# A change to a kernel

A Trainium2 kernel in raw Bass. Each change is traced through the code before it is run; then its result is given, and at the end why.

## The inputs

From the reference program:

~~~python
kernel_name = 'mk_gnn_preln_d4_gnn_r32_5a5eee'
~~~

The reference program's inputs, by name, type and shape:

~~~text
x: float32 [50000, 128]
src: int32 [50000]
dst: int32 [50000]
edge_weight: float32 [50000]
L0_gnn_W1: float32 [128, 128]
L0_gnn_b1: float32 [128]
L0_gnn_W2: float32 [128, 128]
L0_gnn_b2: float32 [128]
L1_gnn_W: float32 [128, 256]
L1_gnn_b: float32 [128]
L2_gnn_W_self1: float32 [128, 256]
L2_gnn_W_neigh1: float32 [128, 256]
L2_gnn_b1: float32 [256]
L2_gnn_W_self2: float32 [256, 128]
L2_gnn_W_neigh2: float32 [256, 128]
L2_gnn_b2: float32 [128]
L3_gnn_We1: float32 [257, 128]
L3_gnn_be1: float32 [128]
L3_gnn_We2: float32 [128, 128]
L3_gnn_be2: float32 [128]
L3_gnn_Wu1: float32 [256, 128]
L3_gnn_bu1: float32 [128]
L3_gnn_Wu2: float32 [128, 128]
L3_gnn_bu2: float32 [128]
L3_gnn_gamma: float32 [128]
L3_gnn_beta: float32 [128]
~~~

## The kernel

This version passes the check below. Parts that the changes do not touch are left out, as marked.

~~~python
from contextlib import ExitStack
import concourse.bass as bass
from concourse import mybir
F32 = mybir.dt.float32
F16 = mybir.dt.float16
I32 = mybir.dt.int32
ALU = mybir.AluOpType
ACT = mybir.ActivationFunctionType
ds = bass.ds
P = 128
NODES = 50000
EDGES = 50000
BLOCKS = 392
# ... lines 14 to 26 left out
Q4 = 4
# ... lines 28 to 33 left out
W4 = Q4 * P
# ... lines 35 to 37 left out
class Chain:
# ... lines 39 to 46 left out
    def mark(self, ins):
        ins.then_inc(self.sem, 1)
        if self.i is None:
            self.done += 1
            return self.done
        self.k += 1
        return self.i, self.per, self.done - self.first * self.per + self.k
# ... lines 54 to 57 left out
    def after(self, mark):
        if not isinstance(mark, int):
            mark = mark[0] * mark[1] + mark[2]
        self.eng.wait_ge(self.sem, mark)
    def link(self, ins):
        self.after(self.mark(ins))
def staggered(eng, parts, chain=None, links=0):
    most = max(lag for lag, _ in parts)
    first = max(1, (most + 3) // 2)
    first += (TURNS - first) % 2
    for n in range(2 * first):
        for lag, do in parts:
            if n >= lag:
                do(*divmod(n - lag, 2))
    with eng.Fori(first, TURNS - 1, 2) as i:
        if chain:
            chain.turn(i, 2 * links, first)
        for b in range(4):
            for lag, do in parts:
                back, parity = divmod(b - lag, 2)
                do(i + back, parity)
        if chain:
            chain.over(TURNS)
    for n in range(GROUPS, GROUPS + most):
        for lag, do in parts:
            if n - lag < GROUPS:
                do(*divmod(n - lag, 2))
def program(nc, a, out):
    with ExitStack() as ctx, ExitStack() as early:
        def sb(name, shape, dt=F32):
            return ctx.enter_context(nc.sbuf_tensor(name, shape, dt))
        def tmp(name, shape, dt=F32):
            return early.enter_context(nc.sbuf_tensor(name, shape, dt))
        def sem(name):
            return ctx.enter_context(nc.semaphore(name))
# ... lines 93 to 99 left out
        x_rank = dram("x_by_rank", [GROUPS, P, W4])
        states = {d: dram(f"state{d}", [GROUPS, P, W4]) for d in (2, 3, 4, 5)}
        h3_d = dram("h3_turned", [GROUPS, P, W4])
        h5_d = dram("h5_turned", [GROUPS, P, W4])
        e_d = dram("messages", [(TILES + US) * P, P])
        deg_row = dram("deg_row", [BLOCKS, P])
        steps_d = dram("message_steps", [1, WINS, STEPW], I32)
        def rows(t, g):
            return t.rearrange("(g j p) d -> g p j d", j=Q4, p=P)[g]
        def q(t):
            return t.rearrange("p (j d) -> p j d", j=Q4)
        def four(t):
# ... lines 112 to 118 stand in the diff
        tab_p = sb("tab_p", [1, WINS, STEPW], I32)
        tab_a = sb("tab_a", [1, WINS, 4], I32)
        tab_w = sb("tab_w", [1, GROUPS + 6], I32); tab_s = sb("tab_s", [1, BLOCKS], I32); tab_t0 = sb("tab_t0", [1, WINS + 2], I32)
        six = [sb(f"six{k}", [P, 8 * GC], I32) for k in range(2)]
        dix = [sb(f"dix{k}", [P, 8 * GC], I32) for k in range(2)]
        w1 = sb("w1", [P, P]); w2 = sb("w2", [P, P]); wlT = sb("wlT", [P, 2, P])
        w31 = sb("w31", [P, 2, 2 * P])
        ws1, wn1 = w31[:, 0, :], w31[:, 1, :]
        w42 = sb("w42", [P, 2, 2, P])
        we1 = sb("we1", [P, 2, P])
        wu1 = sb("wu1", [P, 2, P]); wu2 = sb("wu2", [P, P])
        b1col = sb("b1col", [P, 2]); bu1col = sb("bu1col", [P, 1])
        b1bc = sb("b1bc", [P, P]); we1c = sb("we1c", [P, P])
        wm = sb("wm", [P, P]); cm = sb("cm", [1, P])
        b2bc = sb("b2bc", [P, P]); gam = sb("gam", [P, P]); bet = sb("bet", [P, P]); lbbc = sb("lbbc", [P, P])
        sb2bc = sb("sb2bc", [P, P]); be1bc = sb("be1bc", [P, P]); bu2bc = sb("bu2bc", [P, P])
        XZ = sb("XZ", [P, 4, W4]); XB = XZ[:, 0:2, :]; Z = XZ[:, 2:4, :]; HO = sb("HO", [P, 2, W4]); HT = sb("HT", [P, 2, W4])
        T12 = sb("T12", [P, 2, 2, W4]); T1 = T12[:, :, 0, :]; T2 = T12[:, :, 1, :]; src2T = sb("src2T", [P, TILES], I32)
        MV = sb("MV", [P, 2, Q4, 2]); ST = sb("ST", [P, 2, Q4, 6]); SC = sb("SC", [P, 2, Q4]); BI = sb("BI", [P, 2, Q4]); SD = sb("SD", [P, 2, Q4]); epsc = sb("epsc", [P, 1])
        src_o = tmp("src_o", [P, TILES], I32); dst_o = tmp("dst_o", [P, TILES], I32); ew_o = tmp("ew_o", [P, TILES])
        iota_i = tmp("iota_i", [P, STEPS], I32); iota_h = tmp("iota_h", [P, BLOCKS], F16)
        upper = tmp("upper", [P, P]); upper_h = tmp("upper_h", [P, P], F16)
        lower_h = tmp("lower_h", [P, P], F16); ones_h = tmp("ones_h", [P, P], F16)
# ... lines 142 to 145 left out
        oh_lo = tmp("oh_lo", [P, 4, P], F16); oh_hi = tmp("oh_hi", [P, 4, BLOCKS], F16)
        sg_lo = tmp("sg_lo", [P, 4, P], F16); edge4 = tmp("edge4", [P, TILES, 4], I32)
        steps_c = tmp("steps_c", [P, BLOCKS]); steps_d2 = tmp("steps_d2", [P, BLOCKS]); dmat = tmp("dmat", [P, P])
        oh_bk = tmp("oh_bk", [P, 2 * CH, BLOCKS], F16)
        junk = tmp("junk", [P, 2, BLOCKS])
        deg = tmp("deg", [P, BLOCKS]); dego = tmp("dego", [P, BLOCKS]); degr = tmp("degr", [P, BLOCKS]); dclamp = tmp("dclamp", [P, BLOCKS])
# ... lines 152 to 156 left out
        dT = tmp("dT", [BC, 2, W4]); blkrep = tmp("blkrep", [BC, Q4, P]); nblk = tmp("nblk", [BC, Q4, P])
        dgT = tmp("dgT", [BC, W4])
# ... lines 159 to 165 left out
        m_f = tmp("m_f", [1, STEPS])
        posf = tmp("posf", [P, 2 * CH])
        pos_i = [tmp(f"pos_i{k}", [P, CH], I32) for k in range(2)]
        pack = [tmp(f"pack{k}", [P, CH, 4], I32) for k in range(2)]
        e_in = tmp("e_in", [BC, Q4, P * 4], I32); e_f = tmp("e_f", [BC, P]); e_dst = tmp("e_dst", [BC, Q4, P])
        sel = tmp("sel", [BC, 2, STEPS])
        wl = tmp("wl", [P, 2 * P]); we2 = tmp("we2", [P, P]); we2T = tmp("we2T", [P, P]); be2col = tmp("be2col", [P, 1])
# ... lines 173 to 178 stand in the diff
        H = sb("H", [P, 2, 2, W4])
        ES = sb("ES", [P, 2, W4])
        RB = [w42[0:1, :, :, :].rearrange("p h k d -> p (h k d)"), w31[0:1, :, :].rearrange("p h d -> p (h d)")]
        banks = ctx.enter_context(nc.psum_tensor("banks", [P, 8 * W4], F32))
        ps = [banks[:, k * W4:(k + 1) * W4] for k in range(8)]
        pt = ps[4]
        lanes_p, b1_p, b2_p, lb_p = (ps[7][:, k * P:(k + 1) * P] for k in range(4))
# ... lines 186 to 204 left out
        s_var = sem("variances_made"); s_sd = sem("deviations_made"); s_pre = sem("rows_prepared"); s_ho = sem("rows_normed"); s_tr = sem("rows_turned"); s_ht = sem("turned_copied")
# ... lines 206 to 212 left out
        ONE = {"pre": [1] * 7, "var": [1, 0, 1, 1, 0, 1, 1], "sd": [1, 0, 1, 1, 0, 1, 1], "ho": [1, 1, 1, 1, 0, 1, 0], "tr": [1] * 7, "ht": [1] * 7,
               "mm": [1, 1, 1, 0, 1, 1, 1], "t1": [1, 1, 1, 0, 1, 1, 0], "t2": [0, 0, 1, 0, 1, 1, 0],
# ... lines 215 to 217 left out
        def at(d, w):
            return GROUPS * sum(ONE[w][:d])
        def turns(d, w, i=0):
            return i * TURN[w][min(d, 6)] + TURNS * sum(TURN[w][:d])
        def need(eng, s, value):
            if not isinstance(value, int) or value > 0:
                eng.wait_ge(s, value)
# ... lines 225 to 233 left out
        def held(i, b):
            k = i % (AGR // 2)
            return AG[:, ds(k * (2 * W4) + b * W4, W4)]
        def rows_of(i, b):
            k = i % 2
            return XZ[:, :, :].rearrange("p k d -> p (k d)")[:, ds(k * (2 * W4) + b * W4, W4)]
        def by_vector(b):
            return CH - 1 - b
        def Z4(i, b):
            k = i % 2
            return H[:, :, :, :].rearrange("p k b d -> p (k b d)")[:, ds(k * (2 * W4) + b * W4, W4)]
        def half_of(d, b, k):
            if d == 4:
                return [ps[7 - 3 * h].rearrange("p (j k d) -> p j k d", j=2, k=2)[:, :, k, :] for h in range(2)]
            return [banks[:, 5 * W4:7 * W4].rearrange("p (j k d) -> p j k d", j=Q4, k=2)[:, :, k, :]]
# ... lines 249 to 251 left out
        def stand(eng):
            eng.sem_inc(paced, 1)
        @block.sync
        def _(sp):
# ... lines 256 to 263 left out
            loads = [
                (w1[:, :], a["L0_gnn_W1"]), (w2[:, :], a["L0_gnn_W2"]), (wl[:, :], a["L1_gnn_W"]),
# ... lines 266 to 289 left out
            def store0(i, b):
                sp.wait_ge(s_t1, 2 * i + b + 1)
                stand(sp)
                sp.dma_start(rows(tabs[0], 2 * i + b), q(T1[:, b, :])).then_inc(st[b], 16)
            def spots(g):
                return entries(sp, tab_s[0:1, ds(g * Q4, Q4)], Q4, (BLOCKS - 1) * P)
            sp.wait_ge(s_dgc, 1)
            sp.dma_start(deg_row.rearrange("(k c) p -> c k p", k=Q4), q(dgT[:, :])).then_inc(s_dr, 16)
            def by_rank(i, b):
                g = 2 * i + b
                for j, r in enumerate(spots(g)):
# ... lines 301 to 305 left out
                    sp.dma_start(q(x_rank[g])[:, j, :], a["x"][ds(r, P), :]).then_inc(sx[b], 16)
            staggered(sp, [(1, store0), (1, by_rank)])
# ... lines 308 to 315 left out
            def placed(d, table, buf, ready, done):
                def do(i, b):
                    g = 2 * i + b
                    sp.wait_ge(ready[0], g + (at(d, ready[1]) + 1))
                    stand(sp)
                    for j, r in enumerate(spots(g)):
                        sp.dma_start(table[ds(r, P), :], q(buf[:, b, :])[:, j, :]).then_inc(done[b], 16)
                return do
            def whole_rows(d, table, buf, ready, done):
                def do(i, b):
                    g = 2 * i + b
                    sp.wait_ge(ready[0], g + (at(d, ready[1]) + 1))
                    stand(sp)
                    sp.dma_start(table[g], Z4(i, b) if buf is H else buf[:, b, :]).then_inc(done[b], 16)
                return do
            def loaded(d, table, buf, free, done):
                def do(i, b):
                    g = 2 * i + b
                    need(sp, free[0], g + (at(d, free[1]) - 1))
                    stand(sp)
# ... lines 336 to 340 left out
            staggered(sp, [(0, placed(1, tabs[1], T1, (s_t1, "t1"), st))])
            for k in range(2):
                sp.wait_ge(sx[k], 64 * TURNS)
            def load2(i, b):
                g = 2 * i + b
                need(sp, s_row, g + (at(2, "row") - 1))
                stand(sp)
# ... lines 348 to 352 left out
            staggered(sp, [(1, load2), (5, placed(2, tabs[0], T1, (s_t1, "t1"), st)), (5, whole_rows(2, states[2], T2, (s_t2, "t2"), sv))])
            kept(2, "sv", sv)
            staggered(sp, [(3, placed(3, tabs[1], HO, (s_ho, "ho"), st)), (0, loaded(3, states[2], XB, (s_row, "row"), in_)),
                           (2, whole_rows(3, states[3], H, (s_var, "var"), sv))])
            def placed5(i, b):
                g = 2 * i + b
                sp.wait_ge(s_t1, g + (at(5, "t1") + 1))
                stand(sp)
                sp.wait_ge(s_t2, g + (at(5, "t2") + 1))
                stand(sp)
                for j, r in enumerate(spots(g)):
                    sp.dma_start(pairs.rearrange("(n k) d -> n k d", k=2)[ds(r, P), :, :], T12[:, b, :, j * P:(j + 1) * P]).then_inc(st[b], 16)
            kept(3, "sv", sv)
            kept(3, "sh", sh)
            staggered(sp, [(0, loaded(4, h3_d, Z, (s_mma, "mma"), in_)), (0, loaded(4, states[3], XB, (s_t2, "t2"), late)),
                           (2, whole_rows(4, states[4], T2, (s_t2, "t2"), sv)), (2, placed(4, tabs[0], T1, (s_t1, "t1"), st))])
            kept(4, "sv", sv)
            staggered(sp, [(0, loaded(5, states[4], XB, (s_row, "row"), in_)), (1, whole_rows(5, states[5], H, (s_var, "var"), sv)),
# ... lines 371 to 377 left out
            def store_edges(i, b):
                c = 2 * i + b
                sp.wait_ge(s_gl, c + 1)
                stand(sp)
                sp.dma_start(e_d.rearrange("(c t p) d -> c p t d", t=GC, p=P)[c], q(ES[:, b, :])).then_inc(est[b], 16)
            def load_edges(i, b):
                w = 2 * i + b
                for k in range(2):
                    if isinstance(w, int):
                        sp.wait_ge(est[k], 16 * min((w + 5 - k) // 2, TURNS))
                    else:
                        sp.wait_ge(est[k], i * 16 + 16 * ((b + 5 - k) // 2))
                        stand(sp)
                need(sp, win_done, w + (WINS * 5 - 1))
                stand(sp)
                t0 = entries(sp, tab_t0[0:1, ds(w, 1)], 1, (TILES - 1) * P)[0]
                sp.dma_start(M[:, (2 + b) * US:(3 + b) * US, :], e_d[ds(t0, US * P), :].rearrange("(t p) d -> p t d", p=P)).then_inc(etl[b], 16)
            def late6(i, b):
                g = 2 * i + b
                need(sp, s_fin, g - 1)
                stand(sp)
                sp.dma_start(XB[:, b, :], states[5][g]).then_inc(late[b], 16)
            def load6(i, b):
                g = 2 * i + b
                need(sp, s_mma, g + (at(6, "mma") - 1))
                stand(sp)
                sp.dma_start(H[:, b, 0, :], h5_d[g]).then_inc(in_[b], 16)
                sp.dma_start(RB[b], deg_row.rearrange("(g j) p -> g (j p)", j=Q4)[ds(g, 1), :]).then_inc(in_[b], 16)
            def store6(i, b):
                g = 2 * i + b
                sp.wait_ge(s_fin, g + 1)
                stand(sp)
                for j, r in enumerate(spots(g)):
# ... lines 411 to 415 left out
                    sp.dma_start(out[ds(r, P), :], q(T2[:, b, :])[:, j, :]).then_inc(st[b], 16)
            staggered(sp, [(LEADE + 3, load6), (0, store_edges), (5, load_edges), (LEADE + 5, late6), (LEADE + 7, store6)])
# ... lines 418 to 420 left out
        def _(pool):
# ... lines 422 to 440 left out
            with pool.Fori(0, CHUNKS // 2) as i:
                for b in range(2):
                    pool.wait_ge(s_pack[b], i + 1)
                    stand(pool)
# ... lines 445 to 452 left out
            def lists(turn, h, both):
                col = turn * (16 * GC) + h * (8 * GC)
                n = 8 * GC if not isinstance(turn, int) or turn < GROUPS // 16 else (GROUPS % 16) * GC
                last = nc.gpsimd.tensor_copy(six[h][:, 0:n], (src2T if both else srcT)[:, ds(col, n)])
                if both:
                    last = nc.gpsimd.tensor_copy(dix[h][:, 0:n], dstT[:, ds(col, n)])
                last.then_inc(idx_own, 1)
            def phase(ph, table):
# ... lines 461 to 473 left out
                def chunk(turn, c, free, between=None):
# ... lines 475 to 480 left out
                    stand(pool)
                    for j in range(GC):
                        gather(table, six[c // 8][:, (c % 8) * GC + j:(c % 8) * GC + j + 1], (c % per) * GC + j, chunk_in[c % per])
                    if edge:
                        if between is not None:
                            between()
                            stand(pool)
# ... lines 488 to 490 left out
                def once(turn, c):
# ... lines 492 to 495 left out
                    elif not isinstance(turn, int) or 16 * turn + c >= per:
                        if c % 8 == 0 or not vals:
                            vals[:] = entries(pool, tab_w[0:1, ds(turn * 16 + (c - 8), 8)], 8, WINS - 1)
# ... lines 499 to 523 left out
        def _(act):
            def copy(dst_, src_):
                return nc.scalar.activation(dst_, src_, ACT.Copy)
            def normed(d, src_):
                def do(i, b):
                    g = 2 * i + b
                    act.wait_ge(s_pre, g + (at(d, "pre") + 1))
                    need(act, s_tr, g + (at(d, "tr") - 1))
                    if d == 3:
                        need(act, st[b], turns(3, "st", i))
# ... lines 534 to 540 stand in the diff
                    last.then_inc(s_ho, 1)
                return do
            def deviations(d, free):
                def do(i, b):
                    g = 2 * i + b
                    act.wait_ge(s_var, g + (at(d, "var") + 1))
                    need(act, free[0], g + free[1] - 1)
                    stand(act)
                    nc.scalar.activation(SD[:, b, :], MV[:, b, :, 1], ACT.Sqrt, bias=epsc[:, 0:1]).then_inc(s_sd, 1)
                return do
            def turned(d):
                def do(i, b):
                    g = 2 * i + b
                    act.wait_ge(s_tr, g + (at(d, "tr") + 1))
                    if d in (4, 6):
                        need(act, s_mma, g + (at(d, "mma") - 1))
                    elif d != 3:
                        need(act, s_mm, g + (at(d, "mm") - 1))
                    if d in (3, 5):
                        need(act, sh[b], turns(d, "sh", i))
                    stand(act)
                    copy(HT[:, b, :], ps[3] if d == 0 else pt).then_inc(s_ht, 1)
                return do
            def turned_stored(d, table):
                def do(i, b):
                    g = 2 * i + b
                    act.wait_ge(s_ht, g + (at(d, "ht") + 1))
                    stand(act)
                    act.dma_start(table[g], HT[:, b, :]).then_inc(sh[b], 16)
                return do
            def product(d):
                def do(i, b):
                    g = 2 * i + b
                    act.wait_ge(s_mm, g + (at(d, "mm") + 1))
                    need(act, st[b], turns(d, "st", i))
                    stand(act)
                    from_ = [q(ps[6 + b] if d == 0 else ps[5 + b])] if d < 2 else half_of(d, b, 0)
                    for part, bank in zip(parts_of(d, T1[:, b, :]), from_):
                        last = copy(part, bank)
                    last.then_inc(s_t1, 1)
                return do
            def sums(ph):
                def do(i, b):
                    w = 2 * i + b
                    spot = entries(act, tab_a[0:1, ds(w, 1), :].rearrange("o w k -> o (w k)"), 4, AGR * W4)
                    spot[0:2] = [nc.s_assert_within(x, 0, 3 * W4, skip_runtime_bounds_check_because=why) for x in spot[0:2]]
                    act.wait_ge(win_done, w + (WINS * ph + 1))
                    used = "var" if ph + 1 in (2, 3, 5) else "pre"
                    need(act, s_var if used == "var" else s_pre, w + (at(ph + 1, used) - 2))
                    need(act, ev_act, w + WINS * ph)
                    stand(act)
                    copy(AG[:, ds(spot[2], W4)], banks[:, ds(spot[0], W4)]).then_inc(ev_first, 1)
                    copy(AG[:, ds(spot[3], W4)], banks[:, ds(spot[1], W4)]).then_inc(ev_act, 1)
                return do
            def signs(i, b):
                g = 2 * i + b
                for c in range(by_vector(b)):
                    col = g * CH + c
                    need(act, s_hist, col - 3)
                    stand(act)
                    nc.scalar.activation(sg_lo[:, c, :], iota_f[:, 0:P], ACT.Sign, bias=slo[:, ds(col, 1)])
                    nc.scalar.activation(sg_hi[:, c, :], iota_f[:, 0:BLOCKS], ACT.Sign, bias=shi[:, ds(col, 1)]).then_inc(s_sg, 1)
            act.wait_ge(s_sb, 1)
            staggered(act, [(0, signs)])
            act.wait_ge(s_clamp, 1)
            for t in (nsrc, nsr, ndr):
                last = nc.scalar.activation(t[:, :], t[:, :], ACT.Sqrt)
            last.then_inc(s_pow, 1)
            x_rows = a["x"][0:(GROUPS - 1) * W4].rearrange("(g j p) d -> g p j d", j=Q4, p=P)
            def rows0(i, b):
                g = 2 * i + b
                need(act, s_ho, g - 3)
                need(act, s_var, g - 1)
                stand(act)
                into = q(rows_of(i, b))
                if not isinstance(g, int) or g < GROUPS - 1:
                    for h in range(2):
                        act.dma_start(into[:, 2 * h:2 * h + 2, :], x_rows[g][:, 2 * h:2 * h + 2, :]).then_inc(in_[b], 16)
                    return
# ... lines 620 to 626 stand in the diff
            staggered(act, [(0, sums(0)), (2, turned(1)), (1, normed(1, Z)), (3, product(1))])
            settled(act, 1)
            staggered(act, [(4, normed(2, None)), (1, sums(1)), (4, turned(2)), (5, product(2)), (3, deviations(2, (s_pre, at(2, "pre"))))])
            settled(act, 2)
            staggered(act, [(1, sums(2)), (3, deviations(3, (s_pre, at(3, "pre")))), (5, turned(3)), (3, normed(3, None)), (5, turned_stored(3, h3_d))])
            def hidden4(i, b):
                g = 2 * i + b
                act.wait_ge(s_mma, g + (at(4, "mma") + 1))
                need(act, s_mm, g + (at(4, "mm") - 1))
                stand(act)
                nc.scalar.activation(H[:, b, 0, :], ps[5], ACT.Relu, bias=b1col[:, 0:1])
                nc.scalar.activation(H[:, b, 1, :], ps[6], ACT.Relu, bias=b1col[:, 1:2]).then_inc(s_hid, 1)
            settled(act, 3)
            staggered(act, [(5, product(4)), (0, sums(3)), (2, turned(4)), (3, hidden4)])
            settled(act, 4)
            staggered(act, [(4, normed(5, None)), (1, sums(4)), (5, product(5)), (4, turned(5)), (3, deviations(5, (s_pre, at(5, "pre")))), (4, turned_stored(5, h5_d))])
            def messages(i, b):
                c = 2 * i + b
                act.wait_ge(s_es, c + 1)
                stand(act)
                nc.scalar.activation(ES[:, b, :], ES[:, b, :], ACT.Gelu).then_inc(s_gl, 1)
            def hidden6(i, b):
                g = 2 * i + b
                act.wait_ge(s_mma, g + (at(6, "mma") + 1))
                need(act, s_mm, g + (at(6, "mm") - 1))
                stand(act)
                nc.scalar.activation(H[:, b, 1, :], ps[5], ACT.Gelu, bias=bu1col[:, 0:1]).then_inc(s_hid, 1)
            def copied6(i, b):
# ... lines 655 to 658 left out
                stand(act)
                copy(T1[:, b, :], held(i, b)).then_inc(s_pre, 1)
            settled(act, 5)
            staggered(act, [(1, messages), (LEADE + 5, hidden6), (LEADE + 2, copied6), (LEADE, sums(5)), (LEADE + 6, deviations(6, (s_fin, 0))), (LEADE + 3, turned(6))])
        @block.tensor
        def _(pe):
            mm = nc.tensor.matmul
# ... lines 666 to 671 left out
            mm(ps[7][:, 0:P], we2T[:, :], wu1[:, 1, :], start=True, stop=True)
            mm(ps[7][0:1, P:2 * P], be2col[:, :], wu1[:, 1, :], start=True, stop=True).then_inc(s_wt, 1)
            for k in (0, 1, 4):
                mm(ps[k][:, 0:BLOCKS], zero_h[:, 0:P], oh_bk[:, 0, :], start=True, stop=False, skip_group_check=True)
            def counted(i, b):
                g = 2 * i + b
                mine = by_vector(b)
                for c in range(CH):
                    pe.wait_ge(s_oh, g * CH + (c + 1))
                    mm(ps[1][:, 0:BLOCKS], oh_lo[:, c, :], oh_hi[:, c, :], start=False, stop=False, skip_group_check=True)
# ... lines 682 to 685 left out
                    mm(ps[0 if c < mine else 4][:, 0:BLOCKS], sg_lo[:, c, :], sg_hi[:, c, :], start=False, stop=False, skip_group_check=True).then_inc(s_hist, 1)
            staggered(pe, [(0, counted)])
            pe.wait_ge(s_const, 8)
            pe.wait_ge(s_deg, 1)
            mm(ps[5][:, 0:BLOCKS], dmat[:, :], steps_c[:, :], start=True, stop=True).then_inc(s_df, 1)
            pe.wait_ge(s_deg, 2)
            for k in range(Q4):
                last = mm(ps[2][0:BC, k:k + 1], deg[:, k * BC:(k + 1) * BC], ones[:, 0:1], start=True, stop=True)
# ... lines 694 to 700 left out
            for c in range(Q4):
                last = mm(ps[3][0:BC, c * BC:(c + 1) * BC], ones[0:BC, 0:BC], diag[:, c, :], start=(c == 0), stop=False, skip_group_check=True)
            last.then_inc(s_cr, 1)
            pe.wait_ge(s_pr, 1)
            for n in range(Q4):
                for k in range(Q4):
                    last = mm(ps[2][0:BC, 8 + 2 * n:10 + 2 * n], prec[:, k, n * BC:(n + 1) * BC], pair_in[:, k, :], start=(k == 0), stop=(k == Q4 - 1))
            last.then_inc(s_ro, 1)
            pe.wait_ge(s_diag, 1)
            for k in range(2):
                for c in range(Q4):
                    last = mm(ps[4 + k][:, c * BC:(c + 1) * BC], ones[0:BC, :], diag[:, c, :],
                              start=(c == 0), stop=False, skip_group_check=True)
# ... lines 714 to 716 left out
            for t in range(2):
                for k in range(Q4):
                    mm(ps[t][:, 0:BLOCKS], dT[:, t, k * P:(k + 1) * P], perm[:, k, :], start=(k == 0), stop=(k == Q4 - 1))
            for k in range(Q4):
                last = mm(ps[2][:, 0:BLOCKS], blkrep[:, k, :], perm[:, k, :], start=(k == 0), stop=(k == Q4 - 1))
# ... lines 722 to 726 left out
            def ranked(i, b):
                g = 2 * i + b
                for k in range(CH):
# ... lines 730 to 733 left out
                    mm(bank, ones_h[:, :], oh_bk[:, (c - 1) % (2 * CH), :], start=False, stop=False, skip_group_check=True)
                    mm(bank, lower_h[:, :], oh_bk[:, (c - 2) % (2 * CH), :], start=False, stop=False, skip_group_check=True)
                    mm(bank, upper_h[:, :], oh_bk[:, c, :], start=False, stop=False, skip_group_check=True).then_inc(s_rank, 1)
            def turn_rows(d, src_):
                def do(i, b):
                    g = 2 * i + b
                    if d in (4, 6):
                        pe.wait_ge(s_pre, g + (at(d, "pre") + 1))
                    else:
                        pe.wait_ge(s_ho, g + (at(d, "ho") + 1))
                    need(pe, s_ht, g + at(d, "ht"))
                    if d == 4:
                        need(pe, s_t1, g + (at(4, "t1") - 2))
                        need(pe, s_t2, g + (at(4, "t2") - 2))
                    for j in range(Q4):
                        last = nc.tensor.transpose(q(ps[3] if d == 0 else pt)[:, j, :], q(src_[:, b, :])[:, j, :], ident[:, :])
                    last.then_inc(s_tr, 1)
                return do
            def products(d, w):
                def do(i, b):
                    g = 2 * i + b
                    pe.wait_ge(s_ht, g + (at(d, "ht") + 1))
                    need(pe, s_t1, g + at(d, "t1") - (1 if d < 2 else 0))
                    if d in (2, 5):
                        need(pe, s_t2, g + at(d, "t2"))
                    for j in range(Q4):
                        lhs = q(HT[:, b, :])[:, j, :]
                        if d < 2:
                            last = mm(q(ps[6 + b] if d == 0 else ps[5 + b])[:, j, :], lhs, w, start=True, stop=True)
                        else:
                            half = ps[5 + j // 2][:, (j % 2) * 2 * P:(j % 2 + 1) * 2 * P]
# ... lines 765 to 771 stand in the diff
                w = TABW[kind]
                if kind >= 2:
                    pe.wait_ge(s_tabr, kind - 1)
                for c in range(Q4):
                    pe.wait_ge(s_ge, n + 1)
                    n += 1
                    mm(ps[6 + kind % 2][:, 0:w], ones[0:BC, :], ge[:, 0:w], start=(c == 0), stop=(c == Q4 - 1)).then_inc(s_tabm, 1)
            for n in range(3 * Q4):
# ... lines 780 to 783 left out
            for c in range(Q4):
                pe.wait_ge(s_sel, 2 * c + 1)
                for h, (lo, hi) in enumerate(((0, 512), (512, STEPS))):
                    last = mm(ps[2 + h][:, 0:hi - lo], e_dst[:, c, :], sel[:, 0, lo:hi], start=(c == 0), stop=False)
                last.then_inc(s_selm, 1)
                pe.wait_ge(s_sel, 2 * c + 2)
                for h, (lo, hi) in enumerate(((0, 512), (512, STEPS))):
                    last = mm(ps[2 + h][:, 0:hi - lo], nblk[:, c, :], sel[:, 1, lo:hi], start=False, stop=(c == Q4 - 1))
                last.then_inc(s_selm, 1)
            pe.wait_ge(s_rel, 1)
            def walk(ph):
                if ph == 5:
                    pe.wait_ge(s_steps, 16)
                need(pe, ev_act, WINS * ph)
# ... lines 798 to 804 stand in the diff
                        tab_p[0:1, ds(w, 1), :].rearrange("o w k -> o (w k)"), engines=[pe.engine], min_val=0, max_val=1 << 28,
                        skip_runtime_bounds_check_because=why)[1]
                    rows_at = [nc.s_assert_within(x, 0, (RING - 1) * P if ph < 5 else (US - 1) * P, skip_runtime_bounds_check_because=why) for x in v[0:8]]
# ... lines 808 to 814 stand in the diff
                        source = M[:, :, :].rearrange("p t d -> p (t d)")
                    else:
                        pe.wait_ge(etl[b], i * 16 + 16)
                        source = M[:, (2 + b) * US:(3 + b) * US, :].rearrange("p t d -> p (t d)")
# ... lines 819 to 825 stand in the diff
                return do
            staggered(pe, [(0, walk(0)), (3, products(1, w2[:, :])), (2, turn_rows(1, HO))])
            staggered(pe, [(0, walk(1)), (4, products(2, wlT[:, :, :].rearrange("p k d -> p (k d)"))), (3, turn_rows(2, HO))])
            staggered(pe, [(0, walk(2)), (4, turn_rows(3, HO))])
            def hidden4(i, b):
                g = 2 * i + b
                pe.wait_ge(s_ht, g + (at(4, "ht") + 1))
                pe.wait_ge(in_[b], turns(4, "in", i) + 16)
                need(pe, s_hid, g + at(4, "hid"))
                for h in range(2):
                    mm(ps[5 + h], ws1[:, h * P:(h + 1) * P], Z[:, b, :], start=True, stop=False)
                    last = mm(ps[5 + h], wn1[:, h * P:(h + 1) * P], HT[:, b, :], start=False, stop=True)
                last.then_inc(s_mma, 1)
            def out4(i, b):
# ... lines 840 to 844 left out
                for j in range(Q4):
                    half = ps[7 - 3 * (j // 2)][:, (j % 2) * 2 * P:(j % 2 + 1) * 2 * P]
                    for h in range(2):
                        last = mm(half, q(H[:, b, h, :])[:, j, :], w42[:, h, :, :].rearrange("p k d -> p (k d)"), start=(h == 0), stop=(h == 1))
                last.then_inc(s_mm, 1)
            staggered(pe, [(0, walk(3)), (2, turn_rows(4, HO)), (3, hidden4), (4, out4)])
            staggered(pe, [(0, walk(4)), (4, products(5, we1[:, :, :].rearrange("p k d -> p (k d)"))), (3, turn_rows(5, HO))])
            def hidden6(i, b):
# ... lines 853 to 857 left out
                for j in range(Q4):
                    mm(q(ps[6 + b])[:, j, :], q(H[:, b, 0, :])[:, j, :], ident[:, :], start=(j == 0), stop=False, skip_group_check=True)
                mm(ps[5], wu1[:, 0, :], H[:, b, 0, :], start=True, stop=False)
                mm(ps[5], wm[:, :], HT[:, b, :], start=False, stop=False)
                mm(ps[5], cm[:, :], RB[b], start=False, stop=True).then_inc(s_mma, 1)
            def out6(i, b):
                g = 2 * i + b
                pe.wait_ge(s_hid, g + (at(6, "hid") + 1))
                for j in range(Q4):
                    last = mm(q(ps[6 + b])[:, j, :], q(H[:, b, 1, :])[:, j, :], wu2[:, :], start=False, stop=True, skip_group_check=True)
                last.then_inc(s_mm, 1)
            staggered(pe, [(0, walk(5)), (3, turn_rows(6, T1)), (4, hidden6), (5, out6)])
        @block.vector
        def _(dve):
            v = nc.vector
            chain = Chain(dve, link_v)
            link = chain.link
# ... lines 875 to 883 left out
            link(v.memset(zero_h[:], 0.0))
# ... lines 885 to 894 left out
            v.tensor_scalar(slo[:], slo[:], -1.0, 0.5, ALU.mult, ALU.add)
            link(v.tensor_scalar(shi[:], shi[:], -1.0, 0.5, ALU.mult, ALU.add))
# ... lines 897 to 907 left out
            def spread(d, b, src_, into=None):
# ... lines 909 to 911 left out
                stand(dve)
                for j in range(Q4):
                    last = v.bn_aggr(MV[:, b, j, :] if into is None else into[j], ST[:, b, j, :])
                return last
            def hist(i, b):
                g = 2 * i + b
                for c in range(CH):
                    col = g * CH + c
                    need(dve, s_hist, col - 3)
                    v.tensor_scalar(oh_lo[:, c, :], iota_h[:, 0:P], dlo[:, ds(col, 1)], None, ALU.is_equal)
                    v.tensor_scalar(oh_hi[:, c, :], iota_h[:, :], dhi[:, ds(col, 1)], None, ALU.is_equal).then_inc(s_oh, 1)
                    if c >= by_vector(b):
                        v.tensor_scalar(sg_lo[:, c, :], iota_h[:, 0:P], slo[:, ds(col, 1)], 0.5, ALU.add, ALU.is_equal)
                        v.tensor_scalar(sg_hi[:, c, :], iota_h[:, :], shi[:, ds(col, 1)], 0.5, ALU.add, ALU.is_equal).then_inc(s_so, 1)
            staggered(dve, [(0, hist)])
            dve.wait_ge(s_hist, TILES)
            v.tensor_copy(steps_c[:, :], ps[0][:, 0:BLOCKS]).then_inc(s_deg, 1)
# ... lines 929 to 934 left out
            link(v.tensor_scalar(big[:, :], big[:, :], float(1 << 20), None, ALU.mult))
# ... lines 936 to 939 left out
            link(v.scalar_tensor_tensor(dego[:, :], dego[:, :], 0.25, ps[4][:, 0:BLOCKS], ALU.mult, ALU.add))
            dve.sem_inc(s_deg, 1)
            v.tensor_scalar(nsrc[:, :], dego[:, :], 1.0, None, ALU.max)
# ... lines 943 to 948 left out
            for k in range(Q4):
                last = v.tensor_scalar(diag[:, k, :], ident[0:BC, 0:BC], cntk[:, k:k + 1], None, ALU.mult)
# ... lines 951 to 956 left out
            for k in range(Q4):
                link(v.tensor_scalar(tri[:, :], iota_f[0:BC, 0:BLOCKS], blk[:, k:k + 1], None, ALU.is_gt))
                link(v.scalar_tensor_tensor(tri[:, :], crow, cntk[:, k:k + 1], tri[:, :], ALU.is_equal, ALU.mult))
# ... lines 960 to 965 left out
            for k in range(Q4):
                last = v.tensor_scalar(diag[:, k, :], ident[0:BC, 0:BC], before[:, k:k + 1], None, ALU.mult)
            last.then_inc(s_diag, 1)
            for k in range(Q4):
                v.tensor_scalar(blkrep[:, k, :], ones[0:BC, :], blk[:, k:k + 1], float(P), ALU.mult, ALU.mult)
                v.tensor_scalar(nblk[:, k, :], ones[0:BC, :], blk[:, k:k + 1], float(-P), ALU.mult, ALU.mult)
# ... lines 972 to 983 left out
            link(v.tensor_scalar(dclamp[:, :], degr[:, :], 1.0, None, ALU.max))
            v.reciprocal(rdr[:, :], dclamp[:, :])
            dve.wait_ge(s_dgt, 1)
            v.tensor_copy(dgT[:, :], ps[3][0:BC, :]).then_inc(s_dgc, 1)
            def rank_onehot(col, c):
                v.tensor_scalar(oh_bk[:, c % (2 * CH), :], iota_h[:, :], dhi[:, ds(col, 1)], None, ALU.is_equal).then_inc(s_rk, 1)
# ... lines 990 to 993 left out
            v.reciprocal(nsr[:, :], nsr[:, :])
            v.reciprocal(ndr[:, :], ndr[:, :])
            link(v.reciprocal(nsrc[:, :], nsrc[:, :]))
            def rank(k):
                def do(i, b):
                    g = 2 * i + b
                    c = b * CH + k
                    rank_onehot(g * CH + (k + 1), c + 1)
                    dve.wait_ge(s_rank, g * CH + (k + 1))
                    v.tensor_tensor_reduce(junk[:, c % 2, :], ps[4 + c % 2][:, 0:BLOCKS], oh_bk[:, c, :], 1.0, 0.0,
                                           ALU.mult, ALU.add, posf[:, c:c + 1]).then_inc(s_rr, 1)
                return do
            marks0 = {}
            def stats0(i, b):
# ... lines 1008 to 1010 left out
                marks0["stats"] = chain.mark(last)
            def variances0(i, b):
                chain.after(marks0["stats"])
                stand(dve)
                for j in range(Q4):
                    last = v.bn_aggr(MV[:, b, j, :], ST[:, b, j, :])
                last.then_inc(s_var, 1)
# ... lines 1018 to 1033 stand in the diff
                need(dve, s_scat[b], i * (16 * CH))
# ... lines 1035 to 1041 stand in the diff
                lo = 512 * kind if kind < 2 else 0
                for c in range(Q4):
                    if n:
                        dve.wait_ge(s_tabm, n)
                    n += 1
                    col = (first if kind == 2 else start)[:, c:c + 1]
                    v.tensor_scalar(ge[:, 0:TABW[kind]], iota_f[0:BC, lo:lo + TABW[kind]], col, None, ALU.is_ge).then_inc(s_ge, 1)
                dve.wait_ge(s_tabm, n)
# ... lines 1050 to 1052 left out
                else:
                    ins = v.scalar_tensor_tensor(ls_row[:, :], got[0:1, 0:TILES], -1.0, iota_f[0:1, 0:TILES], ALU.add, ALU.add)
# ... lines 1055 to 1067 left out
            v.tensor_scalar(tab_q[:, :, 0:US], by_win(m_f[:, :]), float(P), None, ALU.mult)
# ... lines 1069 to 1083 left out
            for k in range(2):
                link(v.tensor_scalar(wrap[:, :], slot_f[:, :], float(AGR), float(-AGR), ALU.is_ge, ALU.mult))
# ... lines 1086 to 1089 left out
            link(v.scalar_tensor_tensor(over, over, float(-AGR), wrap[:, 0:WINS], ALU.add, ALU.mult))
# ... lines 1091 to 1094 left out
            v.tensor_scalar(tab_a[:, :, 2:4], slot_f[:, 2:2 * WINS + 2].rearrange("o (w k) -> o w k", k=2), float(W4), None, ALU.mult)
            dve.wait_ge(s_el, 64)
            for n in range(3 * Q4):
# ... lines 1098 to 1107 left out
                if k == 0:
                    v.tensor_scalar(src2T[:, part], got, 2.0, None, ALU.mult)
                if k == 1:
                    v.tensor_scalar(dstT[:, part], got, 2.0, 1.0, ALU.mult, ALU.add).then_inc(s_er, 1)
# ... lines 1112 to 1131 left out
            def onehots(ph):
                def do(i, b):
# ... lines 1134 to 1136 left out
                    ids = dstrel[:, ds(w * US, US)].rearrange("p (s o) -> p s o", o=1).broadcast_to([P, US, P])
# ... lines 1138 to 1142 left out
            def scaled(i, b, col, other, into):
                g = 2 * i + b
                sums_at = held(i, b)
                for j in range(Q4):
                    last = v.scalar_tensor_tensor(q(into)[:, j, :], q(sums_at)[:, j, :], col[:, ds(g * Q4 + j, 1)],
                                                  other(j), ALU.mult, ALU.add)
                return last
            def pre1(i, b):
                g = 2 * i + b
                summed(0, g)
                need(dve, s_ho, g + (at(1, "ho") - 1))
                scaled(i, b, ndr, lambda j: b1_p, Z[:, b, :]).then_inc(s_pre, 1)
            settled(dve, 0)
            constants()
            staggered(dve, [(0, onehots(0)), (2, pre1)])
            def walked(d, col, bias):
                marks = {}
                def roots(i, b):
                    g = 2 * i + b
                    dve.wait_ge(s_sd, g + (at(d, "sd") + 1))
                    need(dve, s_ho, g + (at(d, "ho") - 1))
                    marks["roots"] = chain.mark(v.reciprocal(SC[:, b, :], SD[:, b, :]))
                def offsets(i, b):
                    chain.after(marks["roots"])
                    v.scalar_tensor_tensor(BI[:, b, :], MV[:, b, :, 0], -1.0, SC[:, b, :], ALU.mult, ALU.mult).then_inc(s_pre, 1)
                def biased(i, b):
                    dve.wait_ge(in_[b], turns(d, "in", i) + TURN["in"][d])
                    marks["biased"] = chain.mark(v.tensor_tensor(q(XB[:, b, :]), q(XB[:, b, :]), four(bias), ALU.add))
                def summed_rows(i, b):
                    g = 2 * i + b
                    summed(d - 1, g)
                    if bias is None:
                        dve.wait_ge(in_[b], turns(d, "in", i) + TURN["in"][d])
                    else:
                        chain.after(chain.made(0 if isinstance(g, int) else 1))
                    need(dve, s_ho, g + (at(d, "ho") - 3))
# ... lines 1179 to 1181 left out
                def stats(i, b):
                    dve.wait_ge(s_row, 2 * i + b + (at(d, "row") + 1))
                    stand(dve)
                    for j in range(Q4):
                        last = v.bn_stats(ST[:, b, j, :], q(Z4(i, b))[:, j, :])
                    marks["stats"] = chain.mark(last)
                def variances(i, b):
                    chain.after(marks["stats"])
                    stand(dve)
                    for j in range(Q4):
                        last = v.bn_aggr(MV[:, b, j, :], ST[:, b, j, :])
                    last.then_inc(s_var, 1)
                return roots, offsets, biased, summed_rows, stats, variances
# ... lines 1195 to 1204 left out
            roots, offsets, biased, summed_rows, stats, variances = walked(2, ndr, b2_p)
            staggered(dve, [(5, roots), (5, offsets), (4, summed_rows), (4, stats), (4, variances), (0, onehots(1)), (3, biased),
                            (6, added(2, lambda i, b: [q(Z4(i, b))], sv, "sv"))], chain, 3)
            settled(dve, 2)
            roots, offsets, biased, summed_rows, stats, variances = walked(3, rdr, lb_p)
            staggered(dve, [(4, summed_rows), (4, stats), (4, variances), (0, onehots(2)), (3, biased), (4, roots), (4, offsets)], chain, 3)
            settled(dve, 3)
            def pre4(i, b):
# ... lines 1213 to 1215 left out
                by_row = rdr[:, ds(g * Q4, Q4)].rearrange("p (j o) -> p j o", o=1).broadcast_to([P, Q4, P])
                v.tensor_tensor(q(HO[:, b, :]), q(held(i, b)), by_row, ALU.mult).then_inc(s_pre, 1)
# ... lines 1218 to 1220 left out
            staggered(dve, [(0, onehots(3)), (5, added(4, lambda i, b: parts_of(4, XB[:, b, :]), sv, "sv")), (1, pre4), (3, based4)], chain, 1)
            settled(dve, 4)
            constants()
            roots, offsets, biased, summed_rows, stats, variances = walked(5, rdr, None)
            staggered(dve, [(5, roots), (5, offsets), (4, summed_rows), (4, stats), (4, variances), (0, onehots(4)),
                            (6, added(5, lambda i, b: [four(be1bc)], st, "st"))], chain, 2)
            settled(dve, 5)
            def edges6(i, b):
# ... lines 1229 to 1231 left out
                for j in range(GC):
                    last = v.scalar_tensor_tensor(q(ES[:, b, :])[:, j, :], we1c[:, :], ewT[:, ds(c * GC + j, 1)],
                                                  M[:, b * GC + j, :], ALU.mult, ALU.add)
                link(last)
                v.tensor_tensor(q(ES[:, b, :]), q(ES[:, b, :]), M[:, (2 + b) * GC:(3 + b) * GC, :], ALU.add).then_inc(s_es, 1)
            def updated(i, b):
                g = 2 * i + b
                dve.wait_ge(s_mm, g + (at(6, "mm") + 1))
                link(v.tensor_tensor(q(Z[:, b, :]), q(ps[6 + b]), four(bu2bc), ALU.add))
                spread(6, b, Z[:, b, :]).then_inc(s_var, 1)
            def final(i, b):
                g = 2 * i + b
                dve.wait_ge(s_sd, g + (at(6, "sd") + 1))
                v.reciprocal(SC[:, b, :], SD[:, b, :])
# ... lines 1246 to 1249 left out
                stand(dve)
                for j in range(Q4):
                    last = v.scalar_tensor_tensor(q(T2[:, b, :])[:, j, :], q(Z[:, b, :])[:, j, :], MV[:, b, j, 0:1], gam[:, :], ALU.subtract, ALU.mult)
                link(last)
                for j in range(Q4):
                    last = v.scalar_tensor_tensor(q(T2[:, b, :])[:, j, :], q(T2[:, b, :])[:, j, :], SC[:, b, j:j + 1], q(XB[:, b, :])[:, j, :], ALU.mult, ALU.add)
                last.then_inc(s_fin, 1)
            L = LEADE
            staggered(dve, [(0, edges6), (L + 6, updated), (L - 1, onehots(5)), (L + 7, final)], chain, 4)
# ... lines 1259 to 1276 left out
~~~

## The check

Each version is built for the chip and then run in the instruction-level simulator with its race detector on. The run must end, and the outputs must be finite and agree with the reference within bounds. A version can fail by a data race, a semaphore race, a deadlock, NaN or inf, wrong values, a read of memory that it has not written, or a refusal by the build. The simulator fills memory that was never written with NaN and refuses most reads of bytes that still belong to an earlier tile. The race detector takes semaphore waits and drains, with what follows from them, as order. Queue order serves between TensorE's matmuls and transposes, except in the row-tile case below; on another engine it does not order a compute instruction's write after an earlier compute instruction's read, whatever the distance. It also counts as data races, when nothing orders them, two engines on one PSUM bank and 32-partition quadrant, reads included; two matmuls from different row tiles of one tiling mode into one bank and quadrant; and two Pool instructions in which different Q7 cores both read or both write the same 16 partitions, the cores being counted from each operand's start partition. A wait on an engine's compute instruction covers its earlier compute instructions. Most reads of SBUF or PSUM bytes last written under another tensor's name are refused, padding included.

## Change 1, to the kernel above

~~~diff
--- before.py
+++ after.py
@@ -112,7 +112,7 @@
             return t[:, :].rearrange("p (o d) -> p o d", o=1).broadcast_to([P, Q4, P])
         ident = sb("ident", [P, P])
         lane = sb("lane", [P, P])
-        zero_h = sb("zero_h", [P, W4], F16)
+        zero_h = sb("zero_h", [P, P], F16)
         srcT = sb("srcT", [P, TILES], I32); dstT = sb("dstT", [P, TILES], I32); ewT = sb("ewT", [P, TILES])
         dstrel = sb("dstrel", [P, STEPS])
         nsr = sb("nsr", [P, BLOCKS]); ndr = sb("ndr", [P, BLOCKS]); rdr = sb("rdr", [P, BLOCKS])
@@ -173,6 +173,7 @@
         ones = tmp("ones", [P, P]); zero = tmp("zero", [P, P])
         iota_f = tmp("iota_f", [P, STEPS]); nsrc = tmp("nsrc", [P, BLOCKS]); tab_q = tmp("tab_q", [1, WINS, STEPW], I32)
         sg_hi = oh_bk[:, CH:2 * CH, :]
+        scx, bix = steps_c, dclamp
         early.close()
         AG = sb("AG", [P, (AGR + 1) * W4])
         M = sb("M", [P, RING, P]); OH = sb("OH", [P, 2 * US, P])
@@ -534,7 +535,9 @@
                     stand(act)
                     for j in range(Q4):
                         cell = q(rows_of(i, b) if d == 0 else Z4(i, b) if d in (2, 3, 5) else src_[:, b, :])[:, j, :]
-                        if d == 1:
+                        if d == 0:
+                            last = nc.scalar.activation(q(HO[:, b, :])[:, j, :], cell, ACT.Relu, bias=bix[:, ds(g * Q4 + j, 1)], scale=scx[:, ds(g * Q4 + j, 1)])
+                        elif d == 1:
                             last = nc.scalar.activation(q(HO[:, b, :])[:, j, :], cell, ACT.Relu, bias=0.0, scale=nsr[:, ds(g * Q4 + j, 1)])
                         else:
                             last = nc.scalar.activation(q(HO[:, b, :])[:, j, :], cell, ACT.Relu, bias=BI[:, b, j:j + 1], scale=SC[:, b, j:j + 1])
@@ -620,7 +623,7 @@
                 r0 = (GROUPS - 1) * W4
                 act.dma_start(into[:, 0:2, :], a["x"][r0:r0 + 2 * P].rearrange("(j p) d -> p j d", p=P)).then_inc(in_[b], 16)
                 act.dma_start(into[0:REST, 2, :], a["x"][FULL * P:NODES]).then_inc(in_[b], 16)
-            staggered(act, [(7, product(0)), (6, turned(0)), (5, normed(0, None)), (1, rows0), (3, deviations(0, (s_pre, at(0, "pre"))))])
+            staggered(act, [(3, deviations(0, (s_pre, at(0, "pre")))), (9, product(0)), (7, turned(0)), (5, normed(0, None)), (1, rows0)])
             act.wait_ge(s_rel, 1)
             act.wait_ge(s_tq, 17)
             settled(act, 0)
@@ -765,7 +768,7 @@
                             last = mm(half, lhs, w, start=True, stop=True)
                     last.then_inc(s_mm, 1)
                 return do
-            staggered(pe, [(0, ranked), (7, products(0, w1[:, :])), (6, turn_rows(0, HO))])
+            staggered(pe, [(0, ranked), (8, products(0, w1[:, :])), (6, turn_rows(0, HO))])
             pe.wait_ge(s_t1, GROUPS)
             n = 0
             for kind in range(3):
@@ -798,7 +801,7 @@
                 need(pe, s_t1, at(ph + 1, "t1"))
                 need(pe, s_t2, at(ph + 1, "t2"))
                 for k in range(2):
-                    mm(ps[k], zero_h[:, 0:P], zero_h[:, :], start=True, stop=False, skip_group_check=True)
+                    mm(ps[k][:, 0:1], zero_h[:, 0:P], zero_h[:, 0:1], start=True, stop=False, skip_group_check=True)
                 def do(i, b):
                     w = 2 * i + b
                     v = nc.values_load_multi_w_load_instructions(
@@ -808,7 +811,7 @@
                     sums_at = [nc.s_assert_within(x, 0, 15 * P, skip_runtime_bounds_check_because=why) for x in list(v[8:13]) + [x & 2047 for x in v[13:16]]]
                     fresh_at = [nc.s_assert_within(x >> 16, 0, 3 * W4, skip_runtime_bounds_check_because=why) for x in (v[14], v[13])]
                     need(pe, ev_act, w + (WINS * ph - 1))
-                    mm(banks[:, ds(fresh_at[0], W4)], zero_h[:, 0:P], zero_h[:, :], start=True, stop=False, skip_group_check=True)
+                    mm(banks[:, ds(fresh_at[0], 1)], zero_h[:, 0:P], zero_h[:, 0:1], start=True, stop=False, skip_group_check=True)
                     pe.wait_ge(oh_ready, w + (WINS * ph + 1))
                     if ph < 5:
                         pe.wait_ge(tiles_ready, ((v[15] >> 16) & 511) + (TILES * ph + 1))
@@ -819,7 +822,7 @@
                     for k in range(US):
                         if k == US // 2:
                             need(pe, ev_first, w + WINS * ph)
-                            mm(banks[:, ds(fresh_at[1], W4)], zero_h[:, 0:P], zero_h[:, :], start=True, stop=False, skip_group_check=True)
+                            mm(banks[:, ds(fresh_at[1], 1)], zero_h[:, 0:P], zero_h[:, 0:1], start=True, stop=False, skip_group_check=True)
                         last = mm(banks[:, ds(sums_at[k], P)], OH[:, b * US + k, :], source[:, ds(rows_at[k], P)],
                                   start=False, stop=False, skip_group_check=True)
                     last.then_inc(win_done, 1)
@@ -1018,16 +1021,18 @@
             def roots0(i, b):
                 g = 2 * i + b
                 dve.wait_ge(s_sd, g + 1)
-                need(dve, s_ho, g - 1)
-                marks0["roots"] = chain.mark(v.reciprocal(SC[:, b, :], SD[:, b, :]))
+                stand(dve)
+                marks0["roots"] = chain.mark(v.reciprocal(scx[:, ds(g * Q4, Q4)], SD[:, b, :]))
             def scales0(i, b):
                 g = 2 * i + b
                 chain.after(marks0["roots"])
                 stand(dve)
-                marks0["scales"] = chain.mark(v.tensor_tensor(SC[:, b, :], SC[:, b, :], nsrc[:, ds(g * Q4, Q4)], ALU.mult))
+                marks0["scales"] = chain.mark(v.tensor_tensor(scx[:, ds(g * Q4, Q4)], scx[:, ds(g * Q4, Q4)], nsrc[:, ds(g * Q4, Q4)], ALU.mult))
             def offsets0(i, b):
+                g = 2 * i + b
                 chain.after(marks0["scales"])
-                v.scalar_tensor_tensor(BI[:, b, :], MV[:, b, :, 0], -1.0, SC[:, b, :], ALU.mult, ALU.mult).then_inc(s_pre, 1)
+                stand(dve)
+                v.scalar_tensor_tensor(bix[:, ds(g * Q4, Q4)], MV[:, b, :, 0], -1.0, scx[:, ds(g * Q4, Q4)], ALU.mult, ALU.mult).then_inc(s_pre, 1)
             def placed_rows(i, b):
                 g = 2 * i + b
                 dve.wait_ge(s_rr, g * CH + (CH + 2))
@@ -1035,7 +1040,7 @@
                 stand(dve)
                 v.tensor_copy(pack[b][:, :, :], edge4[:, ds(g * CH, CH), :])
                 v.tensor_copy(pos_i[b][:, :], posf[:, b * CH:(b + 1) * CH]).then_inc(s_pack[b], 1)
-            staggered(dve, [(0, rank(0)), (4, roots0), (0, rank(1)), (3, stats0), (4, scales0), (0, rank(2)), (3, variances0), (4, offsets0),
+            staggered(dve, [(0, rank(0)), (4, roots0), (0, rank(1)), (2, stats0), (4, scales0), (0, rank(2)), (2, variances0), (4, offsets0),
                             (0, rank(3)), (0, placed_rows)], chain, 3)
             n = 0
             for kind in range(3):
~~~

### Trace

1. The diff, hunk by hunk.
 - `zero_h` shrinks from [P, W4] to [P, P] F16.
 - `scx, bix = steps_c, dclamp`: two early [P, BLOCKS] tensors get a second use.
 - `normed(0)` on ACT now takes bias from `bix` and scale from `scx`, at columns g*4+j.
 - ACT layer 0 order and lags: deviations 3 (now first), product 7 to 9, turned 6 to 7, normed 5, rows0 1.
 - PE layer 0: products lag 7 to 8, turn_rows 6.
 - Walk: three bank-clearing matmuls shrink from W4 columns to 1 column.
 - DVE: `roots0`, `scales0`, `offsets0` write `scx`/`bix` instead of `SC`/`BI`; `need(dve, s_ho, g - 1)` goes.
 - DVE layer 0: stats0 and variances0 lag 3 to 2; roots0, scales0 and offsets0 stay at 4.

2. `zero_h`. Printed readers use `zero_h[:, 0:P]` or `zero_h[:, 0:1]`; both fit 128 columns. `link(v.memset(zero_h[:], 0.0))` fills it all. Closed for the printed lines.

3. Lifetime of `scx`/`bix`. Both are freed by `early.close()`, so AG, M, OH, H or ES may overlay them. Can a later tensor be written before ACT finishes `normed(0)`? PE has `pe.wait_ge(s_t1, GROUPS)` before its table matmuls, and s_t1 comes from `product(0)` on ACT, issued after every normed(0). DVE's table loop waits s_tabm from those matmuls, and ACT waits `s_rel`. The pool's gates are left out, but the table work that they must depend on comes after this chain. Names match too: `scx` is written and read as `steps_c`. Columns reach 97*4+3 = 391, inside 392.

4. Old readers of the two buffers. `steps_c` is read by the matmul that increments s_df. `dclamp` is read by `v.reciprocal(rdr[:, :], dclamp[:, :])`; the later `link(v.reciprocal(nsrc...))` waits on DVE and so covers it before the loop. The wait on s_df lies in left-out lines, but dego, built from that result, feeds much later work. No fault is printed.

5. The removed wait `s_ho >= g - 1` protected SC[:, b] and BI[:, b] from being rewritten while normed(0) of g-2 read them. Every group now has its own columns, so that use of the wait is gone. ACT gets `bix` after s_pre >= g+1, and `scales0` precedes offsets0 on DVE with a chain wait, so both operands are visible. A [P,1] SBUF scale and bias are legal for ACTIVATE.

6. Deadlock across the new lags? Index each engine by trip n.
 - DVE n: roots0 of n-4 wants deviations of n-4, ACT trip n-1. stats0 of n-2 wants rows0 of n-2, also ACT trip n-1.
 - ACT n-1: deviations n-4 wants s_var >= n-3, DVE trip n-2, and s_pre >= n-5, group n-6, DVE trip n-2. turned n-8 wants the transpose from PE trip n-2. product n-10 wants products from PE trip n-2. normed n-6 wants offsets from DVE trip n-2. rows0 n-2 wants s_ho >= n-5, issued just before, and s_var >= n-3.
 - PE n-1: turn_rows n-7 wants s_ht >= n-7, turned n-8 at ACT trip n-1, and ho of n-7 at ACT trip n-2. products n-9 wants turned n-9 at ACT trip n-2 and s_t1 >= n-10, product n-11 at ACT trip n-2.
 - DVE trip n wants PE's ranked(n), which follows PE trip n-1, which reaches ACT trip n-1 and then DVE trip n-2. Indices fall around every loop, so no cycle shows.

7. MV slots. `MV` is [P, 2, Q4, 2], indexed by b alone. Writer, variances0: `v.bn_aggr(MV[:, b, j, :], ST[:, b, j, :])`. Readers: deviations(0) on ACT, `MV[:, b, :, 1]`, and offsets0, `MV[:, b, :, 0]`.
 Does the slot survive until offsets0? `staggered` calls `do(*divmod(n - lag, 2))`.
 Old lags, n = 4: variances0 on group 1 (slot 1), offsets0 on group 0 (slot 0). Slot 0 was rewritten at n = 5, after that read.
 New lags: n = 2, variances0 group 0 writes slot 0. n = 3, group 1 writes slot 1. n = 4, in list order: roots0 group 0, stats0 group 2, scales0 group 0, variances0 group 2 writes slot 0, then offsets0 group 0 reads slot 0. The mean read belongs to group 2.
 Middle trip n = 50: variances0 group 48 (slot 0), offsets0 group 46 (slot 0). Inside the Fori, lag 2 and lag 4 have equal parity as well. Tail: GROUPS is 98; n = 98 has no group 96 left over from earlier, but variances0 still runs for 96 (98-2) and offsets0 for 94. At n = 100 variances0 has stopped, so only offsets0 of groups 96 and 97 read their own means.

8. Is that write even ordered with that read? Chain marks at n = 4 are made as roots, stats, scales. variances0 starts with `chain.after(marks0["stats"])` and its last bn_aggr increments only s_var. offsets0 starts with `chain.after(marks0["scales"])`, a mark made by an instruction issued before the bn_aggr. `stand(dve)` only raises `paced`. Nothing on DVE waits on s_var. So four bn_aggr writes of MV[:, 0] are followed directly by a `scalar_tensor_tensor` read of MV[:, 0, :, 0] with no covering wait. The Trainium skill (VectorE page, on the DRAIN) states that the pipeline flush does not make a same-engine read after write safe and a semaphore is needed. This is an unordered pair in SBUF, met at n = 4 and on every schedule.

9. Other side of the slot: ACT's deviations of g-2 against variances0 of g. At n = g+2 roots0 waits `s_sd >= g-1`, which means group g-2 is done, and precedes variances0. Ordered. ST: variances0 of g-2 at trip g, stats0 of g at trip g+2; at trip g+1 scales0 waits on a roots mark issued later than those reads. Ordered.

10. SD[:, b]: deviations g waits s_pre >= g-1, so offsets0 of g-2, after roots0 of g-2 read SD. Ordered, though placed first on ACT now.

11. Walk clears. A start=True matmul of one column clears the bits of the whole 2 KiB bank over the quadrants it writes, as the PSUM page says, here all four, so later start=False writes overwrite untouched columns and add on zeroed column 0. A 128-column block that gets no step would keep stale data; whether every block gets one depends on table lines that are left out. This is met later than step 8 in any case.

12. Weighing. The certain fault is the MV slot: with lags 2 and 4, variances0 of g+2 writes the slot that offsets0 of g reads next, unwaited. Values would be wrong as well, by step 7, but the race detector sees the unordered pair in the first trips, long before outputs are compared. The expected result is a data race on MV.

Verdict before the run: it fails with a data race (chance of passing: 4 in 100).

### Result

The version failed with a data race.

~~~text
RaceCondition: Single-core race (core 0)
READ(MV) without proper synchronization with prior op WRITE(MV) which is DVE instruction #1265, but this READ is only synchronized with DVE instructions through #1261.
Prior Instruction I-27757 : DVE BNStatsAggregate out=[dt.float32@MV_set:[[16, 128], [1, 2]]] in=[dt.float32@ST_set:[[48, 128], [1, 6]]] 
Current Instruction I-27763 : DVE TensorScalarPtr out=[dt.float32@dclamp_set:[[392, 128], [1, 4]]] in=[dt.float32@MV_set:[[16, 128], [2, 4]], -1, dt.float32@steps_c_set:[[392, 128], [1, 4]]] op0=AluOpType.mult reverse0=False op1=AluOpType.mult reverse1=False apply_transpose=False is_tensor_scalar_addr=False is_scalar_tensor_tensor=True is_tensor_tensor_scan=False negate_second_output=False  update:S[rows_prepared]++1
~~~

## Trying a fix

Steps 7 and 8 found this. The read #27763 is `offsets0`, with its output in `dclamp` (`bix`) and its scale in `steps_c`. The prior write #27757 is a `bn_aggr` of `variances0`, DVE instruction #1265, while the read is ordered only through #1261. This repair puts the read first and makes the overwrite wait on it.

~~~diff
--- before.py
+++ after.py
@@ -1014,5 +1014,7 @@
                 marks0["stats"] = chain.mark(last)
             def variances0(i, b):
+                g = 2 * i + b
                 chain.after(marks0["stats"])
+                need(dve, s_pre, g - 1)
                 stand(dve)
                 for j in range(Q4):
@@ -1041,5 +1043,5 @@
                 v.tensor_copy(pack[b][:, :, :], edge4[:, ds(g * CH, CH), :])
                 v.tensor_copy(pos_i[b][:, :], posf[:, b * CH:(b + 1) * CH]).then_inc(s_pack[b], 1)
-            staggered(dve, [(0, rank(0)), (4, roots0), (0, rank(1)), (2, stats0), (4, scales0), (0, rank(2)), (2, variances0), (4, offsets0),
+            staggered(dve, [(0, rank(0)), (4, roots0), (0, rank(1)), (2, stats0), (4, scales0), (0, rank(2)), (4, offsets0), (2, variances0),
                             (0, rank(3)), (0, placed_rows)], chain, 3)
             n = 0
~~~

In each trip `offsets0` of g-2 now reads its own mean before `variances0` of g overwrites the slot, and `s_pre >= g - 1` orders that write after the read. The awaited instruction stands earlier on the same queue, so no cycle arises, and the three chain marks keep their order. The remaining risk is the one-column clear in `walk`: a block without a step would keep stale sums, which rests on table lines left out. Chance of passing: 86 in 100.

The patched version passed the check.

The pass confirms that reading the slot first, with `need(dve, s_pre, g - 1)` on the next write, ends the fault, so the patch cures it (the patched version was not run on a chip). It keeps the new lags, the per-group columns and the one-column clears. It gives up the start of `variances0` before `offsets0` of g-2 is done. No run tested the order and the wait apart, and no other printed line shows the same slip.

## Why change 1 failed

The deciding rule is the detector's: a read on the vector engine needs a wait or an explicit drain that covers the earlier write, and outside TensorE queue order does not order a compute instruction's write after an earlier compute instruction's read either. So the swapped order alone would leave an unordered overwrite, and a wait placed only before the read would leave group 0 with the mean of group 2. The patch's own wait in the failing list order would never end, since the `offsets0` it waits for would stand behind it on the same queue. Before the change, lags 3 and 4 put one trip's write and read in opposite slots, and the stats wait of the next write covered the read. A chip would be harmed by the failing version (not run), since its slot is overwritten even in program order.

The trace in hindsight. The trace's forecast was right, and steps 7 and 8 decided it. Step 9 has a false reason: "at trip g+1 scales0 waits on a roots mark" fails for g = 2, because `scales0` has lag 4 and does not run at trip 3. There the wait on the stats mark inside `variances0` of group 1 covers the earlier reads, so the conclusion stands. Step 3 rested partly on left-out pool gates, and step 11 left open whether every block gets a step. The patched version keeps the reused tensors and the one-column clears, so neither fails this check in the simulator; that says nothing of the chip.

To carry over. When lags in a software pipeline change over a buffer with two slots, compare the writer's lag with that of every reader: a distance of two puts both on one slot in the same trip, so the list order, the reader's wait and the next writer's wait all need checking. With a reader more than two trips behind its writer in the same engine's list, the slot is overwritten first in any list order.
